# A change to a kernel

A Trainium2 kernel in raw Bass. Each change is traced through the code before it is run; then its result is given, and at the end why.

## The inputs

From the reference program:

~~~python
kernel_name = 'mk_gnn_ffn_d1_gnn_r8_6a3e82'
~~~

The reference program's inputs, by name, type and shape:

~~~text
x: float32 [6250, 256]
src: int32 [200000]
dst: int32 [200000]
edge_attr_16: float32 [200000, 16]
edge_attr_4: float32 [200000, 4]
L0_gnn_W_n: float32 [256, 256]
L0_gnn_attn_l: float32 [8, 32, 4]
L0_gnn_attn_r: float32 [8, 32, 4]
L0_gnn_attn_m: float32 [8, 16, 4]
L0_ffn_router_w: float32 [8, 256]
L0_ffn_w1: float32 [8, 682, 256]
L0_ffn_w2: float32 [8, 256, 682]
L0_ffn_w3: float32 [8, 682, 256]
~~~

## The kernel

This version passes the check below. Parts that the changes do not touch are left out, as marked.

~~~python
import concourse.bass as bass
from concourse import mybir
from contextlib import ExitStack
F32 = mybir.dt.float32
I32 = mybir.dt.int32
BF16 = mybir.dt.bfloat16
ALU = mybir.AluOpType
ACT = mybir.ActivationFunctionType
AX = mybir.AxisListType
ds = bass.ds
P = 128
NODES, DIM = 6250, 256
EDGES = 200000
HEADS, HDIM, T, F = 8, 32, 4, 16
HT = HEADS * T
EXPERTS, HID = 8, 682
SLOPE, LN_EPS = 0.2, 1e-5
BLOCKS = -(-NODES // P)
LAST = NODES - (BLOCKS - 1) * P
# ... lines 20 to 28 stand in the diff
QT = QI * G
NI = 16
BT = NI * G
QUADS = NI // QI
BATCHES = -(-((EDGES + BLOCKS * (ITEM - 1)) // ITEM + 1) // NI)
ITEMS = BATCHES * NI
PAD = 5 * 64
NO_NODE = 8192
BIG = 2.0 ** 100
PW = HEADS * (HDIM + 1)
FD = PW + HT
KC = DIM // P
HCH = -(-HID // P)
# ... lines 42 to 48 left out
RW = DIM + 4
RING = 3
W_RING = 2
ROUNDS = BATCHES // 2
LAG = 22
SUM_LAG = 24
ADD_LAG = 25
ROW_ITEMS = 36
# ... lines 57 to 63 stand in the diff
        self.eng, self.sem, self.base = eng, sem, 0
    def __call__(self, ins):
        ins.then_inc(self.sem, 1)
        self.base += 1
        self.eng.wait_ge(self.sem, self.base)
def wait_apart(eng, sem, value, tick):
    eng.wait_ge(sem, value)
    eng.sem_inc(tick, 1)
def flat(ap):
    return ap.rearrange("p a n -> p (a n)")
def join_stats(dve, step, stats, mv, tmp, var_ok, count=1):
    mean = [stats[:, :, 1], stats[:, :, 4]]
    dve.tensor_tensor(tmp[:, :, 0], mean[0], mean[1], ALU.subtract)
    dve.tensor_tensor(tmp[:, :, 1], stats[:, :, 2], stats[:, :, 5], ALU.add)
    step(dve.tensor_tensor(mv[:, :, 0], mean[0], mean[1], ALU.add))
    dve.tensor_scalar(mv[:, :, 0], mv[:, :, 0], 0.5, None, ALU.mult)
    step(dve.scalar_tensor_tensor(tmp[:, :, 0], tmp[:, :, 0], 0.25, tmp[:, :, 0], ALU.mult, ALU.mult))
    dve.scalar_tensor_tensor(mv[:, :, 1], tmp[:, :, 1], 1.0 / DIM, tmp[:, :, 0], ALU.mult, ALU.add).then_inc(var_ok, 1)
    dve.wait_ge(var_ok, count)
def node_view(dram):
    return dram.rearrange("(b p) d -> p b d", p=P)
def gnn_moe_kernel(nc, x, src, dst, edge16, edge4, w_n, attn_l, attn_r, attn_m, router_w, w1, w2, w3, out):
    def dram(name, shape, dt=F32):
# ... lines 87 to 92 stand in the diff
    w2_t = dram("w2_t", (EXPERTS, P, HCH, DIM))
    x2_dram = dram("x2_dram", (ROWS + P, DIM))
    slots_x = dram("slots_x", (SLOTS, RW))
    with ExitStack() as ctx:
        in_steps = []
        def sem(name, lasting=False):
            handle = nc.alloc_semaphore(name=name)
            if not lasting:
                in_steps.append(handle)
            return handle
# ... lines 103 to 106 left out
        def sb(stack, name, shape, dt=F32):
            return stack.enter_context(nc.sbuf_tensor(name, shape, dt))
        def ps(stack, name, shape):
            return stack.enter_context(nc.psum_tensor(name, shape, F32))
        dve_step, act_step, pool_step = (sem(n, lasting=True) for n in ("dve_step", "act_step", "pool_step"))
        dve_steps = Steps(nc.vector, dve_step)
        tick = sem("tick", lasting=True)
        ident = sb(ctx, "ident", [P, P])
# ... lines 115 to 122 left out
        def take(n, count):
            at = [work[:, taken[0] + c * n:taken[0] + (c + 1) * n] for c in range(count)]
            taken[0] += n * count
            assert taken[0] <= (BLOCKS + 1) * PW
            return at
        edges_ctx = ctx.enter_context(ExitStack())
        er = sb(edges_ctx, "er", [P, BLOCKS + 1, HT])
        bm = sb(edges_ctx, "bm", [P, 8, HT])
        base = sb(edges_ctx, "base", [P, ITEMS])
# ... lines 132 to 134 left out
        dst_sb = sb(start_ctx, "dst_sb", [P, COLS + 1], I32)
        src_sb = sb(start_ctx, "src_sb", [P, COLS], I32)
        pen = sb(start_ctx, "pen", [P, COLS])
# ... lines 138 to 152 stand in the diff
            tmp = sb(st, "tmp", [P, BLOCKS, 2])
            rstd = sb(st, "rstd", [P, BLOCKS])
# ... lines 155 to 172 stand in the diff
                    pool.memset(dst_sb[:, :], NO_NODE).then_inc(dst_none, 1)
                    for u in range(2):
                        pool.memset(rec_o[u], 0.0).then_inc(rec_zero, 1)
                    pool.memset(pad_rec[:, :, :], 0.0).then_inc(pad_zero, 1)
                    pool.wait_ge(pad_zero, 1)
                    pool.memset(pad_rec[:, :, 1], float(NO_NODE)).then_inc(pad_ok, 1)
                    pool.memset(pad_rec[:, :, 2], -BIG).then_inc(pad_ok, 1)
# ... lines 180 to 185 stand in the diff
                              allow_small_or_imprecise_dtypes=True).then_inc(consts, 1)
                    pool.iota(part[:, :], pattern=[[0, 1]], base=0, channel_multiplier=1,
                              allow_small_or_imprecise_dtypes=True).then_inc(consts, 1)
                    pool.wait_ge(ident_zero, 1)
                    pool.affine_select(out=ident[:, :], in_=ident[:, :], compare_op=ALU.not_equal, fill=1.0,
                                       base=0, pattern=[[-1, P]], channel_multiplier=1).then_inc(consts, 1)
# ... lines 192 to 244 stand in the diff
                    for h in range(HEADS):
                        k, r = (h * HDIM) // P, (h * HDIM) % P
                        for s, a in enumerate((attn_l, attn_r)):
                            act.dma_start(bd[r:r + HDIM, k, s, h * T:(h + 1) * T], a[h]).then_inc(w_in, 16)
# ... lines 249 to 256 stand in the diff
                    act.wait_ge(wlr_ps, 1)
# ... lines 258 to 301 stand in the diff
                    dve_steps(dve.memset(bm[:, :, :], 0.0))
                    dve_steps(dve.memset(er[:, BLOCKS, :], 0.0))
# ... lines 304 to 356 stand in the diff
                    pe.wait_ge(w_in, 16 * 26)
                    for k in range(KC):
                        for m in range(KC):
                            last = pe.transpose(ps_w[:, k * DIM + m * P:k * DIM + (m + 1) * P],
                                                wall[:, m, k * P:(k + 1) * P], ident[:, :])
# ... lines 362 to 366 left out
                    for m in range(KC):
                        for k in range(KC):
                            last = pe.matmul(ps_t[m][:, 0:2 * HT], wn_t[:, k, m * P:(m + 1) * P],
# ... lines 370 to 404 stand in the diff
            w_iota = sb(st, "w_iota", [P, ITEMS])
            se = sb(st, "se", [BLOCKS, 2])
            nblk = sb(st, "nblk", [BLOCKS, 1])
# ... lines 408 to 418 left out
            b_const, se_ps, nit_ok, cend_ps, passed_ok, blk_ps, blk_ok, list_ps, blk_out, base_in = map(
                sem, ("b_const", "se_ps", "nit_ok", "cend_ps", "passed_ok", "blk_ps", "blk_ok", "list_ps", "blk_out", "base_in"))
            wrow_in = [sem("wrow_in0"), sem("wrow_in1")]
            w_out = [sem("w_out0"), sem("w_out1")]
            turned, turned_sb, out_free = sem("turned"), sem("turned_sb"), [sem("out_free0"), sem("out_free1")]
# ... lines 424 to 429 left out
            with nc.Block() as block:
                @block.sync
                def _(sp):
                    sp.wait_ge(blk_ok, 1)
                    sp.dma_start(blk_d.unsqueeze(0), blk_f[:, :]).then_inc(blk_out, 16)
                    sp.wait_ge(blk_out, 16)
                    sp.dma_start(base[:, :], blk_d.partition_broadcast(P)).then_inc(base_in, 16)
                    with sp.Fori(0, EXPERTS // 2) as i:
                        for u in range(2):
                            sp.wait_ge(turned, i * (2 * TURNS) + (u + 1) * TURNS)
                            e = i * 2 + u
                            sp.dma_start(w2row[u][:, :, :],
                                         w2[ds(e, 1), :, :].rearrange("a (k p) h -> p (a k) h", p=P)).then_inc(wrow_in[u], 16)
                    sp.wait_ge(base_in, 16)
                @block.gpsimd
                def _(pool):
                    pool.memset(tri[:, :], 1.0).then_inc(pool_step, 1)
                    pool.wait_ge(pool_step, 1)
                    pool.affine_select(out=tri[:, :], in_=tri[:, :], compare_op=ALU.is_ge, fill=0.0, base=0,
                                       pattern=[[1, BLOCKS]], channel_multiplier=-1).then_inc(b_const, 1)
                    pool.iota(w_iota[:, :], pattern=[[1, ITEMS]], base=0, channel_multiplier=0,
                              allow_small_or_imprecise_dtypes=True).then_inc(b_const, 1)
                    for u in range(2):
                        pool.memset(w2o[u][:, HCH - 1, :], 0.0).then_inc(out_free[u], 1)
                    with pool.Fori(0, EXPERTS // 2) as i:
                        for u in range(2):
                            e = i * 2 + u
                            pool.wait_ge(turned_sb, i * (2 * TURNS) + ((u + 1) * TURNS + 2))
                            pool.dma_start(w2_t[ds(e, 1), :, :, :].rearrange("a p k n -> (a p) k n"), w2o[u][:, :, :]).then_inc(w_out[u], 16)
                            pool.wait_ge(w_out[u], i * 16 + 16)
# ... lines 460 to 465 stand in the diff
                    dve_steps(dve.tensor_tensor(nblk[:, :], se[:, 1:2], se[:, 0:1], ALU.subtract))
                    dve_steps(dve.tensor_scalar(steps_k[:, :], w_iota[:, :], float(ITEM), None, ALU.mult))
                    dve_steps(dve.tensor_scalar(passed[:, :], steps_k[0:BLOCKS, :], nblk[:, :], 0.0, ALU.is_lt, ALU.add,
                                                accum_out=nit[:, :]))
                    dve.scalar_tensor_tensor(dq[:, :], nit[:, :], -float(ITEM), nblk[:, :], ALU.mult, ALU.add).then_inc(nit_ok, 1)
# ... lines 471 to 479 left out
                    for g in range(2):
                        at = slice(g * HI, (g + 1) * HI)
                        dve_steps(dve.scalar_tensor_tensor(start_f[:, at], w_iota[0:1, at], float(ITEM), ps_b[0:1, g * 512:g * 512 + HI],
                                                           ALU.mult, ALU.add))
# ... lines 484 to 490 stand in the diff
                    pe.matmul(ps_c[0:BLOCKS, 8:9], tri[0:BLOCKS, :], nit[:, :], start=True, stop=True).then_inc(cend_ps, 1)
                    pe.wait_ge(passed_ok, 1)
                    for g in range(2):
# ... lines 494 to 500 left out
                    with pe.Fori(0, EXPERTS // 2) as i:
                        for u in range(2):
                            pe.wait_ge(wrow_in[u], i * 16 + 16)
                            for n, outs in enumerate(weight_turns(u)):
                                pe.wait_ge(turned_sb, i * (2 * TURNS) + (u * TURNS + n + 1))
                                tile = ps_wt[(u * TURNS + n) % 2]
                                for o, w, rows in outs:
                                    k = rows.shape[0]
                                    last = pe.transpose(tile[0:w, o:o + k], rows, ident[0:k, 0:k])
# ... lines 510 to 515 stand in the diff
                            act.wait_ge(out_free[u], i + 1)
                            for n in range(TURNS):
                                act.wait_ge(turned, i * (2 * TURNS) + (2 * TURNS + u * TURNS + n + 1))
# ... lines 519 to 528 left out
        with ExitStack() as st:
            rows = sb(st, "rows", [P, ROW_ITEMS * G, FD])
            idx = [sb(st, f"idx{w}", [P, BT], I32) for w in range(2)]
            rec = [sb(st, f"rec{w}", [P, BT, RC]) for w in range(2)]
# ... lines 533 to 539 left out
            e16 = [sb(st, f"e16_{w}", [P, BT, F]) for w in range(2)]
            mask = [sb(st, f"mask{w}", [P, BT, T]) for w in range(2)]
# ... lines 542 to 564 left out
            scale = sb(st, "scale", [P, HEADS])
# ... lines 566 to 578 left out
            def of_item(ap, u):
                return ap[:, u * G:(u + 1) * G, :]
            def in_tile(ap, j):
                return ap.rearrange("q (p j) -> q j p", j=G)[:, j, :]
            def tile_of(u, j):
                return u * G + j
            def in_ring(k):
# ... lines 586 to 591 stand in the diff
                 "prep_ok", "stored", "prep_ps", "rows_ok", "idx_ok", "taken_ok", "rel_ok", "first_ok", "far_ok", "item_made", "e16_ps", "e16_sb", "term_ps",
                 "term_used", "scored", "xs_ps", "ends_ok", "ends_ps", "linked", "carry_ps", "tops_ok", "back_ps", "less_max", "p_ok", "exp_ok",
                 "less_ok", "scale_ok", "rescaled", "msg_ok", "square_ok", "hot_ok", "acc_done", "added", "e3_const"))
            pen_ok = sem("pen_turned")
            rec_in, dst_row_in, pen_in = ([sem(f"{n}{w}") for w in range(2)] for n in ("rec_in", "dst_row_in", "pen_in"))
            gathered = [sem(f"gathered{q}") for q in range(2 * QUADS)]
            def after(eng, s, value):
                if not isinstance(value, int) or value > 0:
                    eng.wait_ge(s, value)
            def after_apart(eng, s, value):
                if not isinstance(value, int) or value > 0:
                    wait_apart(eng, s, value, tick)
            def batches(i, w, per, off=0):
                return i * (2 * per) + (w * per + off)
            def is_batch(i, w, off=0):
                return not isinstance(i, int) or 0 <= i * 2 + w + off < BATCHES
# ... lines 608 to 621 left out
            with nc.Block() as block:
                @block.sync
                def _(sp):
                    def load_records(batch, w):
                        for u in range(NI):
# ... lines 627 to 632 stand in the diff
                        load_records(batches(i, w, 1, 3), 1 - w)
                    def penalties(i, w):
                        after_apart(sp, pen_ok, batches(i, w, 1, 1))
                        sp.dma_start(pen_in_rows[:, :], pen_d[1 - w].unsqueeze(1).to_broadcast([NI, HEADS, ITEM])).then_inc(pen_in[1 - w], 16)
# ... lines 637 to 643 left out
                        wait_apart(sp, stored, batches(i, w, 32, 96), tick)
                        sp.dma_start(dst_row[w][:, :, :].rearrange("p t n -> p (t n)"), rel_d[w].partition_broadcast(P)).then_inc(dst_row_in[w], 16)
# ... lines 646 to 656 stand in the diff
                def _(pool):
                    def slot(i, w):
                        if not is_batch(i, w):
                            return
                        wait_apart(pool, idx_ok, batches(i, w, 1, 1), tick)
                        for u in range(NI):
                            k = batches(i, w, NI, u)
                            after_apart(pool, acc_done, k - ROW_ITEMS + 1)
                            for j in range(G):
                                t = tile_of(u, j)
                                pool.indirect_dma_start(rows[:, in_ring(k) + j, :], None, table,
                                                        bass.IndirectOffsetOnAxis(ap=idx[w][:, t:t + 1], axis=0)).then_inc(
                                                            gathered[w * QUADS + u // QI], 16)
                    all_slots(slot)
                @block.tensor
# ... lines 672 to 678 stand in the diff
                    def edge_terms(i, at, s):
                        k1 = i * (2 * QUADS) + (at + 1)
                        pe.wait_ge(e16_sb, k1)
                        after(pe, term_used, k1 - 2)
# ... lines 683 to 692 left out
                    def sums(i, at, m):
# ... lines 694 to 697 left out
                        pe.wait_ge(hot_ok, i * (2 * QUADS) + (at // QI + 1))
# ... lines 699 to 754 left out
                def _(act):
                    def copy_e16(i, at, s):
                        k1 = i * (2 * QUADS) + (at + 1)
                        act.wait_ge(e16_ps, k1)
                        after(act, term_ps, k1 - 2)
                        act.copy(e16_t[s % 2][:, :], ps_e16[:, 0:P]).then_inc(e16_sb, 1)
                    def compare(i, at, s, r):
                        k1 = i * (2 * QUADS) + (at + 1)
                        act.wait_ge(dst_row_in[s // QUADS], (i + r) * 16 + 16)
                        after(act, term_ps, k1 - 2)
                        act.activation(hot_t[s % 2][:, :, :], dst_row[s // QUADS][:, s % QUADS * QT:(s % QUADS + 1) * QT, :], ACT.Square,
                                       bias=neg_part[:, 0:1]).then_inc(far_ok, 1)
                    def mark(i, at, s):
                        k1 = i * (2 * QUADS) + (at + 1)
                        act.wait_ge(far_ok, k1)
                        act.activation(hot_t[s % 2][:, :, :], hot_t[s % 2][:, :, :], ACT.Relu, bias=1.0, scale=-1.0).then_inc(item_made, 1)
                    def squares(i, at, m):
# ... lines 772 to 775 left out
                        for j in range(G):
                            t = tile_of(m % NI, j)
                            act.activation(hot[m // QI % 2][:, t % QT, :], iota_row[:, :], ACT.Square, bias=neg_rel[m // NI][:, t:t + 1]).then_inc(square_ok, 1)
                    def one_hot(i, at, s):
                        k1 = i * (2 * QUADS) + (at + 1)
                        act.wait_ge(square_ok, i * (2 * QUADS * QT) + (at + 1) * QT)
                        act.activation(hot[s % 2][:, :, :], hot[s % 2][:, :, :], ACT.Relu, bias=1.0, scale=-1.0).then_inc(hot_ok, 1)
                    def exp_batch(i, w):
                        after(act, msg_ok, batches(i, w, NI, -NI))
                        act.wait_ge(less_max, batches(i, w, 1))
                        act.activation(p_at, weight[:, :, :], ACT.Exp, scale=1.0 / 3.0).then_inc(p_ok, 1)
# ... lines 787 to 793 left out
                    def scales(i, w):
                        act.wait_ge(less_ok, batches(i, w, 1))
                        after(act, rescaled, batches(i, w, 1, -1))
                        act.activation(scale[:, :], less[:, :], ACT.Exp, scale=1.0 / 3.0).then_inc(scale_ok, 1)
                    def turn_penalties(i, w):
                        act.wait_ge(pen_in[w], i * 16 + 16)
                        after(act, tops_ok, batches(i, w, 1))
                        act.copy(pen_t[:, 0:ITEM].rearrange("q (p j) -> q p j", j=G),
                                 pen_in_rows[:, :].rearrange("q (j p) -> q p j", j=G)).then_inc(pen_ok, 1)
# ... lines 803 to 811 stand in the diff
                            at3, s3, _ = quad(w, v, -5)
                            for u in range(QI):
# ... lines 814 to 988 left out
        with ExitStack() as st:
# ... lines 990 to 993 left out
            stats = sb(st, "stats2", [P, BC, 6])
            mv = sb(st, "mv2", [P, BC, 2])
            tmp = sb(st, "tmp2", [P, BC, 2])
            rstd = sb(st, "rstd2", [P, BC])
            eps = sb(st, "eps2", [P, 1])
            xt = [sb(st, f"xt2{u}", [P, KC, P]) for u in range(2)]
# ... lines 1000 to 1018 left out
            count = sb(st, "count", [P, EXPERTS])
# ... lines 1020 to 1027 left out
            ps_t = [ps(st, f"ps_t2{i}", [P, 512]) for i in range(2)]
# ... lines 1029 to 1038 left out
            x_in, x2_out, sent = ([sem(f"{n}{r}") for r in range(RING)] for n in ("xg_in", "x2_out", "sent"))
# ... lines 1040 to 1048 left out
            with nc.Block() as block:
                @block.gpsimd
                def _(pool):
                    pool.iota(rank[:, :], pattern=[[-1, EXPERTS]], base=EXPERTS, channel_multiplier=0,
                              allow_small_or_imprecise_dtypes=True).then_inc(r_const, 1)
                    pool.iota(first_row[:, :], pattern=[[CAP, EXPERTS]], base=0, channel_multiplier=0,
                              allow_small_or_imprecise_dtypes=True).then_inc(r_const, 1)
                    pool.iota(token[:, :], pattern=[[P, BLOCKS]], base=0, channel_multiplier=1,
                              allow_small_or_imprecise_dtypes=True).then_inc(r_const, 1)
# ... lines 1058 to 1106 left out
                    def root(g):
                        act.wait_ge(var_ok, g + 1)
                        act.activation(rstd[:, :], mv[:, :, 1], ACT.Sqrt, bias=eps[:, 0:1]).then_inc(std_ok, 1)
# ... lines 1110 to 1144 left out
                    def turn(b):
                        pe.wait_ge(xn_ok, b + 1)
                        if b >= 2:
                            pe.wait_ge(xt_sb, b - 1)
                        for k in range(KC):
                            last = pe.transpose(ps_t[b % 2][:, k * P:(k + 1) * P], row[b // BC % RING][:, b % BC, k * P:(k + 1) * P], ident[:, :])
                        last.then_inc(xt_ps, 1)
# ... lines 1152 to 1305 left out
        UT = 3
        assert TILES % UT == 0
        taken[0] = 0
        xs, xt, hs, ht, yo = take(RW, UT), take(KC * P, UT), take(HID, UT), take(HCH * P, UT), take(DIM, UT)
# ... lines 1310 to 1323 left out
            def after(eng, s, value):
                if not isinstance(value, int) or value > 0:
                    eng.wait_ge(s, value)
# ... lines 1327 to 1364 left out
                    def copy_xt(i, v):
                        act.wait_ge(xt_ps, i * UT + (v + 1))
                        act.copy(xt[v], ps_t[:, 0:KC * P]).then_inc(xt_sb, 1)
# ... lines 1368 to 1424 left out
                    def turn(i, v):
                        pe.wait_ge(xs_in[v], i * 16 + 16)
                        for k in range(KC):
                            last = pe.transpose(ps_t[:, k * P:(k + 1) * P], xs[v][:, k * P:(k + 1) * P], ident[:, :])
                        last.then_inc(xt_ps, 1)
# ... lines 1430 to 1503 left out
~~~

## The check

Each version is built for the chip and then run in the instruction-level simulator with its race detector on. The run must end, and the outputs must be finite and agree with the reference within bounds. A version can fail by a data race, a semaphore race, a deadlock, NaN or inf, wrong values, a read of memory that it has not written, or a refusal by the build. The simulator fills memory that was never written with NaN and refuses most reads of bytes that still belong to an earlier tile.

## Change 1, to the kernel above

~~~diff
--- before.py
+++ after.py
@@ -20,9 +20,9 @@
 ROWS = BLOCKS * P
 EP, COLS = 125, 1600
 SPREAD = (slice(0, 112), slice(112, EP))
-CHUNK = 100
+CHUNK = 200
 CHUNKS = COLS // CHUNK
-RC = 4 + T + F
+RC = 4 + T
 G = 2
 ITEM = G * P
 QI = 4
@@ -57,7 +57,11 @@
 assert ROUNDS * 2 == BATCHES and EP * COLS == EDGES and PAD >= ITEM + 1 and NI * HEADS == P
 BC = 7
 GROUPS = BLOCKS // BC
-EARLY = 5
+FO = 4
+CHUNK_EVERY = 5
+ACT_COUNTS = range(1, BLOCKS, 2)
+E16_PARTS = 8
+E16_EARLY = 5
 assert BLOCKS % BC == 0 and TILES % BC == 0
 class Steps:
     def __init__(self, eng, sem):
@@ -87,6 +91,7 @@
         return nc.dram_tensor(name, shape, dt, kind="Internal").ap()
     table = dram("table", (ROWS, FD))
     rec_d = dram("rec_d", (EDGES + PAD, RC))
+    e16_d = dram("e16_d", (EDGES + PAD, F))
     blk_d = dram("blk_d", (ITEMS,))
     rel_d = [dram(f"rel_d{w}", (NI * ITEM,), BF16) for w in range(2)]
     pen_d = [dram(f"pen_d{w}", (NI, ITEM)) for w in range(2)]
@@ -138,15 +143,20 @@
         junk = sb(start_ctx, "junk", [P, COLS])
         thr = sb(start_ctx, "thr", [P, BLOCKS])
         cnt = sb(start_ctx, "cnt", [P, BLOCKS + 1])
-        cnt_ok = sem("cnt_ok")
+        cnt_ok, signs_ok, e16_out = sem("cnt_ok"), sem("signs_ok"), sem("e16_out")
+        def copy_e16(eng, n):
+            lo, hi = n * (EDGES // E16_PARTS), (n + 1) * (EDGES // E16_PARTS)
+            eng.dma_start(e16_d[lo:hi, :].rearrange("r f -> (r f)").rearrange("(a n) -> a n", a=200),
+                          edge16[lo:hi, :].rearrange("r f -> (r f)").rearrange("(a n) -> a n", a=200)).then_inc(e16_out, 16)
         with ExitStack() as st:
             xall = sb(st, "xall", [P, BLOCKS, DIM])
             wall = sb(st, "wall", [P, KC, DIM + 2 * HT])
             wn_t = sb(st, "wn_t", [P, KC, DIM])
             bd = sb(st, "bd", [P, KC, 2, HT])
-            pad_rec = sb(st, "pad_rec", [64, PAD // 64, RC])
+            pad_rec = sb(st, "pad_rec", [64, PAD // 64, RC + F])
             taken[0] = 0
-            e16_st, e4_st, rec_o = take(CHUNK * F, 2), take(CHUNK * T, 2), take(CHUNK * RC, 2)
+            e4_st, rec_o, (junk_a,) = take(CHUNK * T, 2), take(CHUNK * RC, 2), take(COLS, 1)
+            thr_a = sb(st, "thr_a", [P, BLOCKS])
             rt_rows = sb(st, "rt_rows", [EXPERTS, DIM])
             stats = sb(st, "stats", [P, BLOCKS, 6])
             mv = sb(st, "mv", [P, BLOCKS, 2])
@@ -155,18 +165,22 @@
             eps = sb(st, "eps", [P, 1])
             xt = sb(st, "xt", [P, 2, KC, P])
             xn = sb(st, "xn", [P, 2, DIM])
-            fo = sb(st, "fo", [P, 2, FD])
+            fo = sb(st, "fo", [P, FO, FD])
             ps_w = ps(st, "ps_w", [P, 512])
             ps_t = [ps(st, f"ps_t{i}", [P, 512]) for i in range(2)]
             ps_f = [ps(st, f"ps_f{i}", [P, 512]) for i in range(2)]
             src_in, pen_ok, rec_zero, pad_zero, pad_ok, rec_ok = map(sem, ("src_in", "pen_ok", "rec_zero", "pad_zero", "pad_ok", "rec_ok"))
             chunk_in, rec_out = ([sem(f"{n}{u}") for u in range(2)] for n in ("chunk_in", "rec_out"))
-            ident_zero, consts, x_in, w_in, dst_in, dst_none = map(
-                sem, ("ident_zero", "consts", "x_in", "w_in", "dst_in", "dst_none"))
+            ident_zero, consts, w_in, dst_in, dst_none = map(
+                sem, ("ident_zero", "consts", "w_in", "dst_in", "dst_none"))
+            x_in = [sem(f"x_in{g}") for g in range(GROUPS)]
             pads, wt_ps, wt_sb, wlr_ps, wall_ok = map(sem, ("pads", "wt_ps", "wt_sb", "wlr_ps", "wall_ok"))
             stats_ok, var_ok, std_ok, xn_ok, xt_ps, xt_sb = map(sem, ("stats_ok", "var_ok", "std_ok", "xn_ok", "xt_ps", "xt_sb"))
             f_ps, f_sb = sem("f_ps"), sem("f_sb")
-            f_out = [sem("f_out0"), sem("f_out1")]
+            f_out = [sem(f"f_out{u}") for u in range(FO)]
+            def chunk_after(b):
+                c, left = divmod(b, CHUNK_EVERY)
+                return c if left == 0 and c < CHUNKS else None
             with nc.Block() as block:
                 @block.gpsimd
                 def _(pool):
@@ -180,6 +194,8 @@
                     pool.iota(thr[:, :], pattern=[[P, BLOCKS]], base=P, channel_multiplier=0,
                               allow_small_or_imprecise_dtypes=True).then_inc(dst_none, 1)
                     pool.memset(cnt[:, 0:1], 0.0).then_inc(dst_none, 1)
+                    pool.iota(thr_a[:, :], pattern=[[P, BLOCKS]], base=P, channel_multiplier=0,
+                              allow_small_or_imprecise_dtypes=True).then_inc(dst_none, 1)
                     pool.memset(ident[:, :], 0.0).then_inc(ident_zero, 1)
                     pool.memset(ones[:, :], 1.0).then_inc(consts, 1)
                     pool.iota(iota_row[:, :], pattern=[[1, P]], base=0, channel_multiplier=0,
@@ -192,53 +208,50 @@
                     pool.memset(zero_row[:, :], 0.0).then_inc(consts, 1)
                 @block.sync
                 def _(sp):
-                    sp.wait_ge(dst_none, 3)
+                    def load_x(g):
+                        lo, hi = g * BC, (g + 1) * BC
+                        if g == GROUPS - 1:
+                            hi -= 1
+                            sp.wait_ge(dve_step, 4)
+                            sp.dma_start(xall[0:LAST, hi, :], x[hi * P:NODES, :]).then_inc(x_in[g], 16)
+                        sp.dma_start(xall[:, lo:hi, :], x[lo * P:hi * P, :].rearrange("(b p) d -> p b d", p=P)).then_inc(x_in[g], 16)
+                    def load_chunk(c):
+                        u = c % 2
+                        for part_of in SPREAD:
+                            sp.dma_start(e4_st[u][part_of, :], edge4.rearrange("(p t) f -> p (t f)", p=EP)[part_of, c * CHUNK * T:(c + 1) * CHUNK * T]).then_inc(chunk_in[u], 16)
+                    def store_chunk(c):
+                        u = c % 2
+                        sp.wait_ge(rec_ok, c + 1)
+                        for part_of in SPREAD:
+                            sp.dma_start(rec_d[0:EDGES, :].rearrange("(p t) c -> p (t c)", p=EP)[part_of, c * CHUNK * RC:(c + 1) * CHUNK * RC],
+                                         rec_o[u][part_of, :]).then_inc(rec_out[u], 16)
+                    load_x(0)
+                    sp.dma_start(wall[:, :, 0:DIM], w_n.rearrange("(k p) d -> p k d", p=P)).then_inc(w_in, 16)
+                    sp.dma_start(rt_rows[:, :], router_w).then_inc(w_in, 16)
+                    sp.wait_ge(dst_none, 4)
                     sp.dma_start(dst_sb[0:1, 1:COLS + 1], dst[0:COLS].unsqueeze(0)).then_inc(dst_in, 16)
                     for lo, hi in ((1, 113), (113, EP)):
                         sp.dma_start(dst_sb[lo:hi, :], bass.AP(dst.tensor, lo * COLS - 1, [(COLS, hi - lo), (1, COLS + 1)])).then_inc(dst_in, 16)
-                    xv = x[0:(BLOCKS - 1) * P, :].rearrange("(b p) d -> p b d", p=P)
-                    sp.dma_start(xall[:, 0:BLOCKS - 1, :], xv).then_inc(x_in, 16)
-                    sp.dma_start(wall[:, :, 0:DIM], w_n.rearrange("(k p) d -> p k d", p=P)).then_inc(w_in, 16)
-                    sp.dma_start(rt_rows[:, :], router_w).then_inc(w_in, 16)
-                    sp.wait_ge(dve_step, 4)
-                    sp.dma_start(xall[0:LAST, BLOCKS - 1, :], x[(BLOCKS - 1) * P:NODES, :]).then_inc(x_in, 16)
+                    load_x(1)
                     for part_of in SPREAD:
                         sp.dma_start(src_sb[part_of, :], src.rearrange("(p t) -> p t", p=EP)[part_of, :]).then_inc(src_in, 16)
-                    def load_chunk(c, u):
-                        for tile, edge in ((e16_st[u], edge16), (e4_st[u], edge4)):
-                            f = edge.shape[1]
-                            for part_of in SPREAD:
-                                sp.dma_start(tile[part_of, :], edge.rearrange("(p t) f -> p (t f)", p=EP)[part_of, ds(c * (CHUNK * f), CHUNK * f)]).then_inc(chunk_in[u], 16)
-                    def store_chunk(c, u):
-                        sp.wait_ge(rec_ok, c + 1)
-                        for part_of in SPREAD:
-                            sp.dma_start(rec_d[0:EDGES, :].rearrange("(p t) c -> p (t c)", p=EP)[part_of, ds(c * (CHUNK * RC), CHUNK * RC)],
-                                         rec_o[u][part_of, :]).then_inc(rec_out[u], 16)
-                    def store_rows(b, u):
+                    for c in range(2):
+                        load_chunk(c)
+                    for g in range(2, GROUPS):
+                        load_x(g)
+                    for b in range(BLOCKS):
                         sp.wait_ge(f_sb, b + 1)
-                        sp.dma_start(table[ds(b * P, P), :], fo[:, u, :]).then_inc(f_out[u], 16)
-                    for u in range(2):
-                        load_chunk(u, u)
-                    with sp.Fori(0, CHUNKS // 2 - 1) as j:
-                        for c in range(2):
-                            for u in range(2):
-                                store_rows(j * 4 + (2 * c + u), u)
-                            store_chunk(j * 2 + c, c)
-                            load_chunk(j * 2 + (2 + c), c)
-                    for c in range(CHUNKS - 2, CHUNKS):
-                        for u in range(2):
-                            store_rows(2 * c + u, u)
-                        store_chunk(c, c % 2)
-                    with sp.Fori(2 * CHUNKS, BLOCKS - 1, 2) as b:
-                        for u in range(2):
-                            store_rows(b + u, u)
-                    sp.wait_ge(f_sb, BLOCKS)
-                    sp.dma_start(table[(BLOCKS - 1) * P:ROWS, :], fo[:, 0, :]).then_inc(f_out[0], 16)
-                    sp.wait_ge(f_out[0], 16 * (BLOCKS // 2 + 1))
-                    sp.wait_ge(f_out[1], 16 * (BLOCKS // 2))
+                        sp.dma_start(table[b * P:(b + 1) * P, :], fo[:, b % FO, :]).then_inc(f_out[b % FO], 16)
+                        c = chunk_after(b - 1)
+                        if c is not None:
+                            store_chunk(c)
+                            if c + 2 < CHUNKS:
+                                load_chunk(c + 2)
+                    for u in range(FO):
+                        sp.wait_ge(f_out[u], 16 * len(range(u, BLOCKS, FO)))
                     for u in range(2):
                         sp.wait_ge(rec_out[u], 32 * (CHUNKS // 2))
-                    sp.wait_ge(pads, 16)
+                    sp.wait_ge(pads, 32)
                 @block.scalar
                 def _(act):
                     act.wait_ge(dve_step, 2)
@@ -249,8 +262,10 @@
                     for j in range(8):
                         act.dma_start(bm[j * F:(j + 1) * F, j, :].rearrange("f (h t) -> f h t", h=HEADS),
                                      attn_m.rearrange("h f t -> f h t")).then_inc(w_in, 16)
-                    act.wait_ge(pad_ok, 2)
-                    act.dma_start(rec_d[EDGES:EDGES + PAD, :].rearrange("(a n) c -> a n c", a=64), pad_rec[:, :, :]).then_inc(pads, 16)
+                    def root(g):
+                        act.wait_ge(var_ok, g + 1)
+                        act.activation(rstd[:, g * BC:(g + 1) * BC], mv[:, g * BC:(g + 1) * BC, 1], ACT.Sqrt, bias=eps[:, 0:1]).then_inc(std_ok, 1)
+                    root(0)
                     act.wait_ge(wt_ps, 1)
                     act.copy(wn_t[:, 0, :], ps_w[:, 0:DIM])
                     act.copy(wn_t[:, 1, :], ps_w[:, DIM:2 * DIM]).then_inc(wt_sb, 1)
@@ -258,44 +273,45 @@
                     for k in range(KC):
                         act.copy(wall[:, k, DIM:DIM + 2 * HT], ps_t[k][:, 0:2 * HT])
                     act.copy(rt[:, :, :], ps_f[0][:, 0:KC * EXPERTS].rearrange("p (k e) -> p k e", k=KC)).then_inc(wall_ok, 1)
-                    act.wait_ge(var_ok, 1)
-                    act.activation(rstd[:, :], mv[:, :, 1], ACT.Sqrt, bias=eps[:, 0:1]).then_inc(std_ok, 1)
-                    def copy_xt(b, u):
+                    def copy_xt(b):
                         act.wait_ge(xt_ps, b + 1)
-                        act.copy(xt[:, u, :, :], ps_t[u][:, 0:KC * P].rearrange("p (k n) -> p k n", k=KC)).then_inc(xt_sb, 1)
-                    def next_xt(b, u):
-                        act.wait_ge(f_ps, b - 1)
-                        copy_xt(b, u)
-                    def pack(j, u):
-                        c = j * 2 + u
-                        act.wait_ge(chunk_in[u], j * 64 + 64)
-                        if not isinstance(j, int):
-                            act.wait_ge(rec_out[u], j * 32)
+                        if b >= 2:
+                            act.wait_ge(f_ps, b - 1)
+                        act.copy(xt[:, b % 2, :, :], ps_t[b % 2][:, 0:KC * P].rearrange("p (k n) -> p k n", k=KC)).then_inc(xt_sb, 1)
+                    def pack(c):
+                        u, at = c % 2, c * CHUNK
+                        act.wait_ge(chunk_in[u], 32 * (c // 2 + 1))
+                        if c >= 2:
+                            act.wait_ge(rec_out[u], 32 * (c // 2))
                         to = rec_o[u][0:EP, :].rearrange("p (t c) -> p t c", c=RC)
-                        act.copy(to[:, :, 0], src_sb[0:EP, ds(c * CHUNK, CHUNK)])
-                        act.copy(to[:, :, 1], dst_sb[0:EP, ds(c * CHUNK + 1, CHUNK)])
-                        act.copy(to[:, :, 2], pen[0:EP, ds(c * CHUNK, CHUNK)])
-                        act.copy(to[:, :, 4:4 + T], e4_st[u][0:EP, :].rearrange("p (t f) -> p t f", f=T))
-                        act.copy(to[:, :, 4 + T:RC], e16_st[u][0:EP, :].rearrange("p (t f) -> p t f", f=F)).then_inc(rec_ok, 1)
+                        act.copy(to[:, :, 0], src_sb[0:EP, at:at + CHUNK])
+                        act.copy(to[:, :, 1], dst_sb[0:EP, at + 1:at + 1 + CHUNK])
+                        act.copy(to[:, :, 2], pen[0:EP, at:at + CHUNK])
+                        act.copy(to[:, :, 4:4 + T], e4_st[u][0:EP, :].rearrange("p (t f) -> p t f", f=T)).then_inc(rec_ok, 1)
+                    def count(b):
+                        act.activation(junk_a, dst_sb[:, 1:COLS + 1], ACT.Sign, bias=thr_a[:, b:b + 1], scale=-1.0,
+                                       accum_out=cnt[:, b + 1:b + 2]).then_inc(signs_ok, 1)
+                    act.wait_ge(pad_ok, 2)
+                    act.dma_start(rec_d[EDGES:EDGES + PAD, :].rearrange("(a n) c -> a n c", a=64), pad_rec[:, :, 0:RC]).then_inc(pads, 16)
+                    act.dma_start(e16_d[EDGES:EDGES + PAD, :].rearrange("(a n) c -> a n c", a=64), pad_rec[:, :, RC:RC + F]).then_inc(pads, 16)
+                    copy_xt(0)
+                    copy_xt(1)
                     act.wait_ge(rec_zero, 2)
                     act.wait_ge(src_in, 32)
                     act.wait_ge(pen_ok, 1)
-                    copy_xt(0, 0)
-                    copy_xt(1, 1)
-                    for c in range(2):
-                        pack(0, c)
-                        for u in range(2):
-                            next_xt(2 * c + 2 + u, u)
-                    with act.Fori(1, CHUNKS // 2) as j:
-                        for c in range(2):
-                            pack(j, c)
-                            for u in range(2):
-                                next_xt(j * 4 + (2 * c + 2 + u), u)
-                    with act.Fori(2 * CHUNKS + 2, BLOCKS - 1, 2) as b:
-                        for u in range(2):
-                            next_xt(b + u, u)
-                    act.wait_ge(f_ps, BLOCKS - 2)
-                    copy_xt(BLOCKS - 1, 0)
+                    for b in range(BLOCKS):
+                        if b + 2 < BLOCKS:
+                            copy_xt(b + 2)
+                        if b % BC == 2 and b // BC + 1 < GROUPS:
+                            root(b // BC + 1)
+                        c = chunk_after(b)
+                        if c is not None:
+                            pack(c)
+                            if c >= CHUNKS - E16_EARLY:
+                                copy_e16(act, c - (CHUNKS - E16_EARLY))
+                        if b in ACT_COUNTS:
+                            act.wait_ge(signs_ok, ACT_COUNTS.index(b))
+                            count(b)
                 @block.vector
                 def _(dve):
                     dve_steps(dve.memset(bd[:, :, :, :], 0.0))
@@ -304,53 +320,59 @@
                     dve_steps(dve.memset(xall[:, BLOCKS - 1, :], 0.0))
                     dve_steps(dve.memset(eps[:, :], LN_EPS))
                     dve_steps(dve.memset(fo[:, :, :], 0.0))
+                    def spread(g):
+                        at = slice(g * BC, (g + 1) * BC)
+                        dve.wait_ge(x_in[g], 32 if g == GROUPS - 1 else 16)
+                        for b in range(g * BC, (g + 1) * BC):
+                            dve.bn_stats(stats[:, b, :], xall[:, b, :]).then_inc(stats_ok, 1)
+                        dve.wait_ge(stats_ok, BC * (g + 1))
+                        join_stats(dve, dve_steps, stats[:, at, :], mv[:, at, :], tmp[:, at, :], var_ok, g + 1)
+                    def roots(g):
+                        at = slice(g * BC, (g + 1) * BC)
+                        dve.wait_ge(std_ok, g + 1)
+                        dve_steps(dve.reciprocal(rstd[:, at], rstd[:, at]))
+                    def norm(b):
+                        if b >= 2:
+                            dve.wait_ge(xt_ps, b - 1)
+                        dve.tensor_scalar(xn[:, b % 2, :], xall[:, b, :], mv[:, b, 0:1],
+                                          rstd[:, b:b + 1], ALU.subtract, ALU.mult).then_inc(xn_ok, 1)
+                    def count(b):
+                        dve.tensor_scalar(junk[:, :], dst_sb[:, 1:COLS + 1], thr[:, b:b + 1], 0.0, ALU.is_lt, ALU.add,
+                                          accum_out=cnt[:, b + 1:b + 2]).then_inc(cnt_ok, 1)
+                    def rows_out(b):
+                        dve.wait_ge(f_ps, b + 1)
+                        if b >= FO:
+                            dve.wait_ge(f_out[b % FO], 16 * (b // FO))
+                        to, got = fo[:, b % FO, :], ps_f[b % 2]
+                        dve.tensor_copy(to[:, 0:PW].rearrange("p (h d) -> p h d", h=HEADS)[:, :, 0:HDIM],
+                                        got[:, 0:DIM].rearrange("p (h d) -> p h d", h=HEADS))
+                        dve.tensor_copy(to[:, PW:FD], got[:, DIM:DIM + HT])
+                        dve.tensor_copy(er[:, b, :], got[:, DIM + HT:DIM + 2 * HT]).then_inc(f_sb, 1)
+                    spread(0)
+                    dve.wait_ge(dst_none, 4)
+                    dve_steps(dve.tensor_scalar(thr_a[:, :], thr_a[:, :], -0.5, None, ALU.add))
+                    roots(0)
+                    norm(0)
+                    norm(1)
                     dve.wait_ge(dst_in, 48)
                     dve_steps(dve.memset(dst_sb[0:1, 0:1], -1))
                     dve_steps(dve.tensor_tensor(pen[:, :], dst_sb[:, 1:COLS + 1], dst_sb[:, 0:COLS], ALU.is_equal))
                     dve.tensor_scalar(pen[:, :], pen[:, :], BIG, -BIG, ALU.mult, ALU.add).then_inc(pen_ok, 1)
-                    def count(b):
-                        dve.tensor_scalar(junk[:, :], dst_sb[:, 1:COLS + 1], thr[:, ds(b, 1)], 0.0, ALU.is_lt, ALU.add,
-                                          accum_out=cnt[:, ds(b + 1, 1)]).then_inc(cnt_ok, 1)
-                    for b in range(EARLY):
-                        count(BLOCKS - EARLY + b)
-                        dve.wait_ge(cnt_ok, b + 1)
-                    dve.wait_ge(x_in, 32)
-                    with dve.Fori(0, BLOCKS // BC) as c:
-                        for j in range(BC):
-                            dve.bn_stats(flat(stats[:, ds(c * BC + j, 1), :]), flat(xall[:, ds(c * BC + j, 1), :])).then_inc(stats_ok, 1)
-                    dve.wait_ge(stats_ok, BLOCKS)
-                    join_stats(dve, dve_steps, stats, mv, tmp, var_ok)
-                    dve.wait_ge(std_ok, 1)
-                    dve_steps(dve.reciprocal(rstd[:, :], rstd[:, :]))
-                    def norm(b, u):
-                        dve.tensor_scalar(xn[:, u, :], flat(xall[:, ds(b, 1), :]), mv[:, ds(b, 1), 0],
-                                          rstd[:, ds(b, 1)], ALU.subtract, ALU.mult).then_inc(xn_ok, 1)
-                    def rows_out(b, u):
-                        dve.wait_ge(f_ps, b + 1)
-                        dve.tensor_copy(fo[:, u, 0:PW].rearrange("p (h d) -> p h d", h=HEADS)[:, :, 0:HDIM],
-                                        ps_f[u][:, 0:DIM].rearrange("p (h d) -> p h d", h=HEADS))
-                        dve.tensor_copy(fo[:, u, PW:FD], ps_f[u][:, DIM:DIM + HT])
-                        dve.tensor_copy(er[:, ds(b, 1), :], ps_f[u][:, DIM + HT:DIM + 2 * HT].unsqueeze(1)).then_inc(f_sb, 1)
-                    norm(0, 0)
-                    norm(1, 1)
-                    for u in range(2):
-                        dve.wait_ge(xt_ps, u + 1)
-                        norm(2 + u, u)
-                        rows_out(u, u)
-                    with dve.Fori(2, BLOCKS - 3, 2) as b:
-                        for u in range(2):
-                            dve.wait_ge(xt_ps, b + (u + 1))
-                            norm(b + (2 + u), u)
-                            dve.wait_ge(cnt_ok, b + (u + EARLY - 2))
-                            count(b + (u - 2))
-                            dve.wait_ge(f_out[u], b * 8)
-                            rows_out(b + u, u)
-                    for b in range(BLOCKS - 3, BLOCKS):
+                    counted = 0
+                    for b in range(BLOCKS):
                         if b + 2 < BLOCKS:
-                            dve.wait_ge(xt_ps, b + 1)
-                            norm(b + 2, b % 2)
-                        dve.wait_ge(f_out[b % 2], (b - b % 2) * 8)
-                        rows_out(b, b % 2)
+                            norm(b + 2)
+                        if b not in ACT_COUNTS:
+                            dve.wait_ge(cnt_ok, counted)
+                            count(b)
+                            counted += 1
+                        rows_out(b)
+                        g = b // BC + 1
+                        if g < GROUPS:
+                            if b % BC == 1:
+                                spread(g)
+                            if b % BC == 4:
+                                roots(g)
                 @block.tensor
                 def _(pe):
                     pe.wait_ge(consts, 5)
@@ -370,35 +392,28 @@
                                              bd[:, k, :, :].rearrange("p s h -> p (s h)"), start=(k == 0), stop=(k == KC - 1))
                     last.then_inc(wlr_ps, 1)
                     pe.wait_ge(wall_ok, 1)
-                    def turn(b, u):
+                    def turn(b):
                         pe.wait_ge(xn_ok, b + 1)
+                        if b >= 2:
+                            pe.wait_ge(xt_sb, b - 1)
                         for k in range(KC):
-                            last = pe.transpose(ps_t[u][:, k * P:(k + 1) * P],
-                                                xn[:, u, k * P:(k + 1) * P], ident[:, :])
+                            last = pe.transpose(ps_t[b % 2][:, k * P:(k + 1) * P],
+                                                xn[:, b % 2, k * P:(k + 1) * P], ident[:, :])
                         last.then_inc(xt_ps, 1)
-                    def project(u):
+                    def project(b):
+                        pe.wait_ge(xt_sb, b + 1)
+                        if b >= 2:
+                            pe.wait_ge(f_sb, b - 1)
                         for k in range(KC):
-                            last = pe.matmul(ps_f[u][:, 0:DIM + 2 * HT], xt[:, u, k, :], wall[:, k, :],
+                            last = pe.matmul(ps_f[b % 2][:, 0:DIM + 2 * HT], xt[:, b % 2, k, :], wall[:, k, :],
                                              start=(k == 0), stop=(k == KC - 1))
                         last.then_inc(f_ps, 1)
-                    turn(0, 0)
-                    turn(1, 1)
-                    for u in range(2):
-                        pe.wait_ge(xt_sb, u + 1)
-                        turn(2 + u, u)
-                        project(u)
-                    with pe.Fori(2, BLOCKS - 3, 2) as b:
-                        for u in range(2):
-                            pe.wait_ge(xt_sb, b + (u + 1))
-                            turn(b + (2 + u), u)
-                            pe.wait_ge(f_sb, b + (u - 1))
-                            project(u)
-                    for b in range(BLOCKS - 3, BLOCKS):
-                        pe.wait_ge(xt_sb, b + 1)
+                    turn(0)
+                    turn(1)
+                    for b in range(BLOCKS):
                         if b + 2 < BLOCKS:
-                            turn(b + 2, b % 2)
-                        pe.wait_ge(f_sb, b - 1)
-                        project(b % 2)
+                            turn(b + 2)
+                        project(b)
         with ExitStack() as st:
             steps_k = sb(st, "steps_k", [P, ITEMS])
             tri = sb(st, "tri", [P, BLOCKS])
@@ -460,6 +475,9 @@
                             pool.sem_inc(out_free[u], 1)
                 @block.vector
                 def _(dve):
+                    signs = cnt[:, 1 + ACT_COUNTS.start:1 + BLOCKS:2]
+                    dve.wait_ge(signs_ok, len(ACT_COUNTS))
+                    dve.tensor_scalar(signs, signs, 0.5, COLS / 2.0, ALU.mult, ALU.add).then_inc(cnt_ok, 1)
                     dve.wait_ge(b_const, 2)
                     dve.wait_ge(se_ps, 1)
                     dve_steps(dve.tensor_copy(se[:, :], ps_c[0:BLOCKS, 0:2]))
@@ -484,7 +502,7 @@
                     dve_steps(dve.tensor_scalar(start_i[:, 0:ITEMS], start_f[:, :], float(EDGES), None, ALU.min))
                 @block.tensor
                 def _(pe):
-                    pe.wait_ge(cnt_ok, BLOCKS)
+                    pe.wait_ge(cnt_ok, BLOCKS - len(ACT_COUNTS) + 1)
                     pe.matmul(ps_c[0:BLOCKS, 0:1], cnt[:, 0:BLOCKS], ones[:, 0:1], start=True, stop=True)
                     pe.matmul(ps_c[0:BLOCKS, 1:2], cnt[:, 1:BLOCKS + 1], ones[:, 0:1], start=True, stop=True).then_inc(se_ps, 1)
                     pe.wait_ge(nit_ok, 1)
@@ -510,6 +528,8 @@
                                 last.then_inc(turned, 1)
                 @block.scalar
                 def _(act):
+                    for n in range(E16_EARLY, E16_PARTS):
+                        copy_e16(act, n)
                     act.sem_inc(turned_sb, 2)
                     with act.Fori(0, EXPERTS // 2) as i:
                         for u in range(2):
@@ -586,6 +606,7 @@
                 return k % ROW_ITEMS * G
             def one_ahead(i, w):
                 return (i, 0) if w else (i - 1, 1)
+            e16_in = [sem(f"e16_in{w}") for w in range(2)]
             (prep_ok, stored, prep_ps, rows_ok, idx_ok, taken_ok, rel_ok, first_ok, far_ok, item_made, e16_ps, e16_sb, term_ps, term_used, scored, xs_ps,
              ends_ok, ends_ps, linked, carry_ps, tops_ok, back_ps, less_max, p_ok, exp_ok, less_ok, scale_ok, rescaled, msg_ok, square_ok, hot_ok,
              acc_done, added, e3_const) = map(sem, (
@@ -627,6 +648,12 @@
                             k0 = sp.value_load(start_i[0:1, ds(batch * NI + u, 1)], min_val=0, max_val=EDGES)
                             sp.dma_start(of_item(rec[w], u).rearrange("p j c -> p (j c)"),
                                          rec_d[ds(k0, ITEM), :].rearrange("(p j) c -> p (j c)", j=G)).then_inc(rec_in[w], 16)
+                    def features(i, w):
+                        after_apart(sp, e16_ps, batches(i, w, QUADS, QUADS))
+                        for u in range(NI):
+                            k0 = sp.value_load(start_i[0:1, ds(batches(i, w, NI, 2 * NI + u), 1)], min_val=0, max_val=EDGES)
+                            sp.dma_start(of_item(e16[w], u).rearrange("p j f -> p (j f)"),
+                                         e16_d[ds(k0, ITEM), :].rearrange("(p j) f -> p (j f)", j=G)).then_inc(e16_in[w], 16)
                     def records(i, w):
                         after_apart(sp, idx_ok, batches(i, w, 1, 2))
                         after_apart(sp, taken_ok, batches(i, w, 1, 2))
@@ -646,11 +673,14 @@
                     def slot(i, w):
                         if is_batch(i, w, 3):
                             records(i, w)
+                        if is_batch(i, w, 2):
+                            features(i, w)
                         if is_batch(i, w, 1):
                             penalties(i, w)
                         if is_batch(i, w, 2):
                             targets(i, w)
                     load_records(0, 0)
+                    sp.wait_ge(e16_out, 16 * E16_PARTS)
                     all_slots(slot)
                     sp.wait_ge(rec_in[0], 16 * NI * (BATCHES // 2))
                 @block.gpsimd
@@ -672,7 +702,7 @@
                 def _(pe):
                     def turn_e16(i, at, s, r):
                         k1 = i * (2 * QUADS) + (at + 1)
-                        pe.wait_ge(taken_ok, (i + r) * 2 + (s // QUADS + 1))
+                        pe.wait_ge(e16_in[s // QUADS], 16 * NI * (i + r + 1))
                         after(pe, e16_sb, k1 - 1)
                         pe.transpose(ps_e16[:, 0:P], e16[s // QUADS][:, s % QUADS * QT:(s % QUADS + 1) * QT, :].rearrange("p t f -> p (t f)"),
                                      ident[:, :]).then_inc(e16_ps, 1)
@@ -803,9 +833,7 @@
                     def unpack(i, w):
                         act.wait_ge(rec_in[w], i * (16 * NI) + 32 * NI)
                         after(act, term_used, batches(i, w, QUADS, QUADS))
-                        after(act, e16_ps, batches(i, w, QUADS, QUADS))
-                        act.copy(mask[w][:, :, :], rec[w][:, :, RC - F - T:RC - F])
-                        act.copy(e16[w][:, :, :], rec[w][:, :, RC - F:RC]).then_inc(taken_ok, 1)
+                        act.copy(mask[w][:, :, :], rec[w][:, :, RC - T:RC]).then_inc(taken_ok, 1)
                     def slot(i, w):
                         for v in range(QUADS):
                             at2, s2, r2 = quad(w, v, 2)
~~~

### Trace

1. Hunks in order.
- Constants: CHUNK 200, so CHUNKS = 8; RC = 8; FO = 4, CHUNK_EVERY = 5, ACT_COUNTS = 1, 3, …, 47 (24 entries), E16_PARTS = 8, E16_EARLY = 5.
- DRAM: `e16_d` (EDGES + PAD, F).
- Start phase tiles: `signs_ok`, `e16_out`, `copy_e16`, `pad_rec` width RC + F, `junk_a`, `thr_a`, `fo` with four slots, `x_in` per group, `f_out` per slot.
- Pool: iota `thr_a`.
- Sync: grouped x loads, chunks, row stores unrolled.
- Scalar: `root(g)`, `pack`, Sign counts, e16 copies, pads.
- Vector: grouped statistics, half the counts.
- Tensor: `turn`/`project` unrolled.
- Second phase: `signs` correction, new `cnt_ok` total, three more e16 copies.
- Edge phase: `features` DMA into `e16[w]`, `e16_in`, a changed wait in `turn_e16`, a shorter `unpack`.

2. Sizes. `take` draws 800·2 + 1600·2 + 1600 = 6400 columns against 50·264 = 13200. `fo` grows by 2·296·4 = 2368 bytes and `thr_a` adds 196; growth is small. `pad_rec` stays 24 wide, since 8 + 16 = 24. The record layout keeps src, dst, pen, zero and four e4 values; `mask` reads RC−T:RC = 4:8, the same columns as before. Column 3 comes from the `rec_o` memset, waited by `rec_zero` 2.

3. x loads. Groups 0–5 give 16 each; group 6 gives 32 from two DMAs (blocks 42–47, then 106 rows of block 48). `spread(6)` waits 32, the full total. Is the padding memset ordered? `sp.wait_ge(dve_step, 4)` matches memsets bd, bm, er, xall. The statistics use `stats_ok` 7(g+1) and `var_ok` g+1; `join_stats` takes that count through its existing parameter. Closed.

4. Does the group pipeline cycle? DVE runs `spread(1)` at b=1, ACT `root(1)` at b=2, DVE `roots(1)` at b=4, and norm(7) is first called at b=5. ACT at b=2 first needs copy_xt(4): `xt_ps` 5, from norm(4) at DVE b=2, after the spread. DVE at b=4 needs only ACT b=2. For the last group, `spread(6)` is at b=36 and norm(42) at b=40. Before the loop, ACT `root(0)` needs only x_in[0], and DVE `roots(0)` needs only that root. No cycle.

5. Double buffers. Is `xn` overwritten early? norm(b) waits `xt_ps` b−1, so turn(b−2) is complete. turn(b) waits `xt_sb` b−1; copy_xt(b) waits `f_ps` b−1; project(b) waits `f_sb` b−1. At b=0 PE issues turn(2), which needs `xt_sb` 1, then project(0); ACT copy_xt(2) wants `f_ps` 1 and does not block project(0). At b=48 no turn remains and project(48) needs `xt_sb` 49, from ACT's b=46. `ps_t` and `ps_f[0]` are shared with the weight copies, but PE waits `wall_ok` first.

6. Row slots. rows_out(4) waits f_out[0] ≥ 16, rows_out(48) waits 192; exactly twelve stores precede it in slot 0. Final waits are 13, 12, 12, 12 times 16. Each semaphore has one store in flight.

7. Chunks. `chunk_after` yields b = 0, 5, …, 35; b = −1 leaves remainder 4, so None. pack(2) at ACT b=10 wants chunk_in[0] 64 and rec_out[0] 32. Sync stores chunk 0 at its b=1 after `rec_ok` 1 and then loads chunk 2, so the e4 tile is already read. Sync at b=6 wants `f_sb` 7 and `rec_ok` 2, both reached before ACT b=10. Final rec_out is 128 per slot: four chunks of 32. Pads total 32 from two DMAs.

8. Sign counts. `thr_a` becomes threshold − 0.5, so Sign gives +1 for dst below and −1 otherwise, never zero; the sum is 2n − 1600, and 0.5·sum + 800 = n. Partitions 125–127 hold 8192 and give 0. Has ACT ordered its reads? dst is covered by `pen_ok`; the in-place `thr_a` update precedes norm(0) on DVE after a waited step, and ACT has passed `xt_ps` 1. `junk_a` reuse waits index 0, 1, …, 23. Output and accumulator are fp32; the Trainium skill's ScalarE pages allow a pointer bias, an immediate scale and an accumulator output. A wait for 0 is met at once.

9. `signs` is cnt[:, 2:50:2], columns 2 to 48, the 24 written by ACT at b+1. DVE waits `signs_ok` 24. PE waits 49 − 24 + 1 = 26 = 25 DVE counts plus the correction, which comes last on DVE. Complete.

10. e16 copies. ACT issues n = 0–4 at c = 3–7, then n = 5–7 in the second phase: 8·16 = 128, the value Sync awaits. Each covers 25000 rows, 400000 elements, as 200 × 2000. Padding is 64·5 = 320 rows and k0 + 256 ≤ EDGES + 320. All rows are written before the wait passes. Could a phase-end clear lose `e16_out`, which is not `lasting`? Lines 103–106 and 519–528 are left out. `cnt_ok`, made beside it, does survive from the first block into the second; nothing printed shows a clear before the edge phase. This stays an unresolved risk.

11. `features(i, w)` at batch b = 2i+w loads batch b+2 into e16[w], after `e16_ps` ≥ 4b+4. Those are all four transposes of batch b, the tile's former content. With i=−1 the guard is non-positive and items 0–15 (w=0) or 16–31 (w=1) load. `turn_e16` waits 256·(i+r+1), the full sum for that batch; the next batch in the same tile is not issued until the transposes finish, so partial increments cannot mix. This respects the DMA page's warning on sharing a semaphore.

12. Does Sync deadlock there? At slot b it waits for batch b's transposes before sending penalties for b+1 and dst rows for b+2. Batch b's compare needs rows sent in slot b−2, its penalties were sent in slot b−1, and its e16 in slot b−2. Nothing printed in batch b's transposes needs Sync's remainder of slot b. The old `unpack` held ACT on the same `e16_ps` value.

13. Removed waits. PE no longer waits `taken_ok`; does a mask reader lose its order? ACT unpacks batch b+2 in slot b, and the later `copy_e16` on the same strict-FIFO queue increments `e16_sb`, which PE needs for the terms. The printed lookahead `quad(w, v, 2)` keeps that copy after the unpack, and ACT completion order is already what `rec_ok` on the last of several copies uses. Mask reuse still waits `term_used`. The reader itself is left out. `records` still protects `rec` through `idx_ok` and `taken_ok`.

14. Weighing: no printed line yields a fault; counts, buffers and values agree. The riskiest new access is the DMA into `e16[w]`, closed by `after_apart(sp, e16_ps, ...)` and the full `e16_in` wait. The residual danger is `e16_out` across phases. The forecast is a pass.

Verdict before the run: it passes the check (chance of passing: 75 in 100).

### Result

The version passed the check. It also gave the right result on a Trainium2 chip.

## Why change 1 passed

A near version failed with a data race:

~~~text
RaceCondition: Single-core race (core 0)
READ(thr_a) without proper synchronization with prior op WRITE(thr_a) which is Pool instruction #14, but this READ is only synchronized with Pool instructions through #4.
Prior Instruction I-61 :  PL Iota out=[dt.float32@thr_a_set:[[49, 128], [1, 49]]] pattern=[[128, 49]] base=128 channel_multiplier=0  update:S[dst_none]++1
[cut]
~~~

From that version to this one:

~~~diff
--- before.py
+++ after.py
@@ -350,4 +350,5 @@
                         dve.tensor_copy(er[:, b, :], got[:, DIM + HT:DIM + 2 * HT]).then_inc(f_sb, 1)
                     spread(0)
+                    dve.wait_ge(dst_none, 4)
                     dve_steps(dve.tensor_scalar(thr_a[:, :], thr_a[:, :], -0.5, None, ALU.add))
                     roots(0)
~~~

The place where order could most easily break is the new tile `thr_a`. Pool writes it with an iota that increments `dst_none`. DVE then rewrites it in place, `thr_a[:, :], thr_a[:, :], -0.5`, and ACT reads it in the Sign counts. `dve.wait_ge(dst_none, 4)` keeps the first pair right. Four increments exist: the `dst_sb` memset, the `thr` iota, the `cnt` memset and the `thr_a` iota, so 4 is met only when the iota is done.

Without that line nothing else orders the pair. `spread(0)` waits on `x_in[0]`, and Sync issues `load_x(0)` before its own `sp.wait_ge(dst_none, 4)`. `dve.wait_ge(dst_in, 48)`, which does carry Pool's order through Sync, stands after `norm(1)`, too late for `thr_a`, though early enough for `thr`.

The near version lacks exactly that line, and its message names the Pool Iota on `thr_a` with `update:S[dst_none]++1` as Pool instruction #14, while the read is ordered only through #4. The message does not print the reader; the missing line makes the DVE add the likely one. The rule comes from the message, and the architecture page agrees: engines synchronize only through semaphores. ACT is covered by the waited DVE step before `norm(0)`, then `xn_ok` and `xt_ps`.

The trace in hindsight. The forecast was right, but no step closed the risk that the near version shows. Step 8 followed `thr_a` from the DVE update to ACT and never asked how Pool's iota precedes that update; `dve.wait_ge(dst_none, 4)` is not quoted anywhere.

Step 4 is false in "needs only that root": `roots(0)` also stands behind `dst_none` 4. It is false too in "needs only `x_in[0]`": ACT first waits `dve_step` 2. Its "needs only ACT b=2" leaves out `f_out[0]` 16, for which `rows_out(4)` waits. None of these closes a cycle. Step 3's "then 106 rows" reverses the order: the 106 rows are issued first.

Steps 10, 12 and 13 rested partly on left-out lines. The pass settles step 10's doubt about `e16_out` and step 12's about a deadlock for the simulator; the correct chip run agrees.

To carry over. When a change adds a tile that Pool fills and another engine rewrites before use, trace the first access from Pool's increment to that engine, and check that the wait with the full count stands before it rather than a few instructions later.
